# ReLU attention, then a routed layer with local and heavy attention

A Trainium2 kernel in raw Bass, and a series of changes to it. Each change is traced through the code, then its result is given.

Each engine runs its own program, and semaphores alone order them. In the first phase the tensor engine loops over 8 heads and 4 sequences: it accumulates the attention result of sequence b in bank b of `ps`, puts scores in banks 4 to 6 and uses bank 7 for the projections and for weight products, which the scalar and vector engines copy out. The vector engine's `sums` then adds the residual `xnT` to banks 0 to 3 and writes `sT`, and the phase of local windowed attention begins, with `b_project` in banks 0 and 1, `b_values` and `b_turn_probs` in banks 2 and 3, and `b_scores` in banks 4 and 5. Between the two phases eight late products of `cv` and `co` are copied into `W2C`. The routed heavy attention follows, over the rows and columns that an iterative descent selected during the first phase.

## The inputs

The reference program's inputs, by name, type and shape:

~~~text
L0_attn_x: float32 [4, 512, 128]
L0_attn_Wq: float32 [8, 128, 128]
L0_attn_Wk: float32 [8, 128, 128]
L0_attn_Wv: float32 [8, 128, 128]
L0_ffn_ln_g: float32 [128]
L0_ffn_ln_b: float32 [128]
L0_ffn_w_qkv: float32 [3072, 128]
L0_ffn_w_lo: float32 [128, 1024]
L0_ffn_rt_q: float32 [2, 128]
L0_ffn_rt_kv: float32 [2, 128]
L0_ffn_qnorm_g: float32 [2, 128]
L0_ffn_cnorm_g: float32 [2, 128]
L0_ffn_null_kv: float32 [2, 2, 16, 1, 64]
L0_ffn_w_q: float32 [2, 1024, 128]
L0_ffn_w_kv: float32 [2, 2048, 128]
L0_ffn_w_out: float32 [2, 128, 1024]
~~~

## The kernel

This version passes the check below. Parts that the changes do not touch are left out, as marked.

~~~python
from contextlib import ExitStack
import numpy as np
import concourse.bass as bass
from concourse import mybir
P = 128
B, N, D = 4, 512, 128
BLK = N // P
NB = B * BLK
HA = 8
DH = 64
H = 16
PAIRS = H // 2
W = 64
NW = N // W
ON_ACT = (3, 4)
WQ = NW - 1
G = 2
NQ, NKV = 32, 128
NITER = 20
CTX = N - W
KV_W0 = 2
KV_ROWS = (WQ - KV_W0) * B * G
Q_ROWS = WQ * B * G
Q_AT = 64
NEG = -1.0e30
TAKEN = -3.0e38
EPS = [max(4.0 * 0.7**i, 0.03) for i in range(NITER + 1)]
LOWEST = -87.33655
SCALE = DH**-0.5
UNITS = 4
F32 = mybir.dt.float32
BF16 = mybir.dt.bfloat16
ALU = mybir.AluOpType
ACT = mybir.ActivationFunctionType
AX = mybir.AxisListType
def kv_row(w, g, b):
    return (w - KV_W0) * G * B + g * B + b
def q_row(w, g, b):
    return w * G * B + g * B + b
def shape_constants():
# ... lines 41 to 48 left out
    c["cos"] = np.tile(cos.T, (P // (DH // 2), 1))
    c["sin"] = np.tile(sin.T, (P // (DH // 2), 1))
# ... lines 51 to 72 left out
    c["eps"] = np.tile(np.stack([1.0 / e, e]).astype(f)[None], (P, 1, 1))
    c["iota"] = np.tile(np.arange(1, P + 1, dtype=f), (P, 1))
# ... lines 75 to 78 left out
CONSTS = ["ident", "causal", "cos", "sin", "window", "rmask", "rinvk", "half", "eps", "iota", "own", "fold"]
def build(nc, dram, out):
    ctx = ExitStack()
    with ctx:
        def sb(name, shape, dt=F32):
            return ctx.enter_context(nc.sbuf_tensor(name, shape, dt))
        def sem(name):
            return ctx.enter_context(nc.semaphore(name))
# ... lines 87 to 115 left out
        NK = sb("NK", [P, G, H])
        NV = sb("NV", [H, G, D])
        gscr = sb("gscr", [P, D])
        RS = sb("RS", [P, CTX])
        RU = sb("RU", [P, CTX])
        RE = sb("RE", [P, CTX])
# ... lines 122 to 134 left out
        EARLY = 14848
        early = sb("early", [P, EARLY])
        STAGE = 13824
        stage = sb("stage", [P, STAGE])
        def part(region, at, shape):
            size = int(np.prod(shape))
            names = "abcdef"[:len(shape)]
            v = region[:, at:at + size]
            if len(shape) == 1:
                return v, at + size
            spec = f"p ({' '.join(names)}) -> p {' '.join(names)}"
            return v.rearrange(spec, **{n: s for n, s in zip(names, shape)}), at + size
# ... lines 147 to 152 left out
        dead_in_b = o
        GA, o = part(early, o, [HA, D])
        wvT, o = part(early, o, [HA, D])
        after_b = o
        wqk_in, o = part(early, o, [PAIRS, 2, 2, 2, DH // 2])
# ... lines 158 to 161 left out
        bv, o = part(stage, o, [PAIRS, D])
        aq, o = part(stage, o, [HA, D])
        ak, o = part(stage, o, [HA, D])
        RTk, o = part(stage, o, [B, KV_ROWS])
        RTq, o = part(stage, o, [WQ * B, Q_ROWS])
# ... lines 167 to 172 left out
        ck, o = part(stage, o, [G * PAIRS, D])
        cv, o = part(stage, o, [G * PAIRS, D])
        co, o = part(stage, o, [G * PAIRS, D])
        assert o <= STAGE, o
        stats = sb("stats", [P, NB, 6])
# ... lines 178 to 236 left out
        ps = ctx.enter_context(nc.psum_tensor("ps", [P, 8, N], F32))
# ... lines 238 to 255 left out
        prep_in = sem("prep_in")
        w_out = sem("w_out")
        w_in = sem("w_in")
        logits = sem("logits")
        r_start = sem("r_start")
# ... lines 261 to 265 left out
        v_out = sem("v_out")
        v_in = sem("v_in")
        sc_out = sem("sc_out")
        relu_in = sem("relu_in")
        diag_in = sem("diag_in")
        pv_done = sem("pv_done")
        sT_in = sem("sT_in")
        codes = sem("codes")
        qk_out = sem("qk_out")
# ... lines 275 to 329 left out
        N_CONST = len(CONSTS) - 1 + 7
        def at_least(eng, s, n):
            if not isinstance(n, int) or n > 0:
                eng.wait_ge(s, n)
        def sweep(eng, n, body):
            body(0, True, False)
            with eng.Fori(1, n - 1) as i:
                body(i, False, False)
            body(n - 1, False, True)
        def sequences(eng, body):
            body(0, 0, 0, None)
            for g in range(G):
                if g > 0:
                    body(g, 0, g * B, (g - 1, B - 1, g * B - 1))
                with eng.Fori(1, B) as b:
                    body(g, b, b + g * B, (g, b - 1, b + (g * B - 1)))
        LAST = (G - 1, B - 1, G * B - 1)
        A_STEPS = [[(m, m * P, m * P, (m + 1) * P) for m in range(BLK)],
# ... lines 348 to 350 left out
        J_GA, J_WV, J_XNT, J_XLNT, J_END = 0, 2, 4, 8, 12
        STEP_HEADS = NITER // UNITS
        NU = B * PAIRS
        NG = NU // 2
        PLACED = 2 * 2 * 16
        W2C_LATE = 8
        W2C_IN_A = 8 - W2C_LATE
        W_NULL, W_W2C = 2 * UNITS, 2 * UNITS + 1
        @block.sync
        def _(sp):
# ... lines 361 to 378 left out
            sp.dma_start(wvT, dram["WvT"]).then_inc(s_wv, 16)
            for t, name in ((cq, "cq"), (ck, "ck"), (cv, "cv"), (co, "co")):
                sp.dma_start(t, dram[name]).then_inc(s_wc, 16)
            sp.dma_start(wqk_in.rearrange("p a k h f d -> p a (k h f d)"), dram["wqk"]).then_inc(s_wqk, 16)
            def place(j, qk, a):
                sp.wait_ge(rot_in, 2 * (2 * j + qk + 1))
                for f in range(2):
                    for h in range(2):
                        at, to = W * a + DH // 2 * h, DH * h + DH // 2 * f
                        sp.dma_start(qkT[to:to + DH // 2, j % 2, qk, a, :],
                                     rot[at:at + DH // 2, qk, f, :]).then_inc(qk_placed[qk][a], 16)
# ... lines 390 to 401 left out
        def _(pool):
# ... lines 403 to 435 left out
            def head(h):
                at_least(pool, y_out, 4 * h)
                pool.tensor_copy(gscr[:], GA[:, h, :]).then_inc(g_loaded, 1)
# ... lines 439 to 445 left out
            t.then_inc(s_wq, 1)
            with pool.Fori(2, HA) as h:
                head(h)
            def add(s):
                k, qk = s % 2, s % 2
                pool.wait_ge(sT_in, 2 if s == 0 else B)
                pool.wait_ge(roped, s + 1)
                if s >= 2:
# ... lines 454 to 461 left out
            def shifted(u):
                pool.wait_ge(vB_in, u + 1)
                if u >= 2:
                    pool.wait_ge(ax_out, 2 * (u - 1))
                pool.tensor_copy(vS[0:W, u % 2], vB[0:W, u % 2])
                pool.drain()
                pool.tensor_copy(vS[W:P, u % 2, 1:BLK], vB[W:P, u % 2, 0:BLK - 1]).then_inc(vS_in, 1)
                pool.drain()
            def pick_columns(b):
                if b == 0:
                    pool.wait_ge(qcode_in, 1)
                for j in range(BLK):
                    for g in range(G):
                        r = g * B + b
                        t = pool.tensor_scalar(OHQ[:, b * BLK + j, g * W:(g + 1) * W], iota[:, 0:W],
                                               qcode[:, j, r:r + 1], None, ALU.is_equal)
                t.then_inc(ohq_in, 1)
# ... lines 479 to 504 left out
            def sequence(g, b, it, before):
                onehots(g, b, it, 1)
                onehots(g, b, it, 2)
                for k in range(3, 6):
                    onehots(g, b, it, k)
                    if k == 3 and not before:
                        pool.wait_ge(loc_in, B)
                        pool.memset(oT[:], 0.0).then_inc(oT_zero, 1)
# ... lines 513 to 520 left out
        def _(pe):
            def bank(i, n=1):
                return ps[:, i] if n == 1 else ps[:, i:i + n]
            def job(k):
                at_least(pe, prep_in, k - 3)
                return bank(4 + k % 4)
            def product(to, j, lhs, rhs):
                for k in range(4):
                    h = 8 * (j // 2) + 2 * k + j % 2
                    rows = slice(DH * (h % 2), DH * (h % 2 + 1))
                    t = pe.matmul(to[:, k * D:(k + 1) * D], lhs[rows, h // 2, :], rhs[rows, h // 2, :],
                                  start=True, stop=True)
                return t
            pe.wait_ge(s_wa, 32)
            for j in range(2):
                to = job(J_GA + j)
                for k in range(4):
                    t = pe.matmul(to[:, k * D:(k + 1) * D], aq[:, 4 * j + k, :], ak[:, 4 * j + k, :],
# ... lines 539 to 542 left out
            for j in range(2):
                to = job(J_WV + j)
                for k in range(4):
                    t = pe.transpose(to[:, k * P:(k + 1) * P], bv[:, 4 * j + k, :], ident[:])
                t.then_inc(prep_out, 1)
            for b in range(B):
                to = job(J_XNT + b)
                pe.wait_ge(s_xn, b + 1)
                for k in range(BLK):
                    t = pe.transpose(to[:, k * P:(k + 1) * P], xn[:, b * BLK + k, :], ident[:])
                t.then_inc(prep_out, 1)
            for b in range(B):
                to = job(J_XLNT + b)
                pe.wait_ge(s_xh2, b + 1)
                for k in range(BLK):
# ... lines 558 to 575 left out
            for b in range(B):
                pe.matmul(bank(b), identb[:], zerob[:], start=True, stop=False)
            def a_y(h, b, jobs=0):
                u = 4 * h + b
                pe.wait_ge(g_loaded, h + 1)
                at_least(pe, v_in, u)
                if jobs:
                    pe.wait_ge(w_in, min(jobs, W_W2C + W2C_IN_A))
                pe.matmul(bank(7), gscr[:], xnT[:, b, :], start=True, stop=True).then_inc(y_out, 1)
            def a_v(h, b):
                u = 4 * h + b
                pe.wait_ge(y_in, u + 1)
                for k in range(BLK):
                    t = pe.matmul(ps[:, 7, k * D:(k + 1) * D], xnT[:, b, k * P:(k + 1) * P],
                                  wvT[:, bass.ds(h, 1), :].rearrange("p o d -> p (o d)"), start=True, stop=True)
                t.then_inc(v_out, 1)
# ... lines 592 to 603 left out
            def a_sums(h, b, s):
                u = 4 * h + b
                if s == 0:
                    pe.wait_ge(v_in, u + 1)
                    pe.wait_ge(diag_in, u + 1)
                else:
# ... lines 610 to 613 left out
                return t
            def weights(job, prior):
                pe.wait_ge(v_in, prior)
                at_least(pe, w_in, job)
                if job == 0:
                    pe.wait_ge(s_wc, 64)
                if job == W_NULL:
                    pe.wait_ge(s_null, 1)
                    for g in range(G):
                        for p in range(PAIRS):
                            pe.matmul(ps[:, 7, g * H:(g + 1) * H], cq[:, g * PAIRS + p, :], nkb[:, g, p, :],
                                      start=(p == 0), stop=(p == PAIRS - 1))
                        for p in range(PAIRS):
                            t = pe.matmul(ps[0:H, 7, P * (g + 1):P * (g + 2)], nvb[:, g, p, :],
                                          co[:, g * PAIRS + p, :], start=(p == 0), stop=(p == PAIRS - 1))
                elif job < W_NULL:
                    t = product(bank(7), job, cq, ck)
                else:
                    t = product(bank(7), job - W_W2C, cv, co)
                t.then_inc(w_out, 1)
            def close(b):
                pe.matmul(bank(b), identb[:], zerob[:], start=False, stop=True).then_inc(pv_done, 1)
            def b_project(s):
                j, qk = divmod(s, 2)
                b, p = divmod(2 * j, PAIRS)
                if s > 0:
                    pe.wait_ge(roped, s)
                for f in range(2):
                    t = pe.matmul(bank(f), wqk[:, qk, f, p // 2, :], xlnT[:, b, :], start=True, stop=True)
                t.then_inc(qk_out, 1)
            a_y(0, 0)
            a_v(0, 0)
            def head(h, first, last):
                for b in range(UNITS):
                    nh, nb = (h, b + 1) if b < UNITS - 1 else (h + 1, 0)
                    more = not (last and b == UNITS - 1)
                    at = 2 * b + (0 if first else W_W2C)
                    jobs = (at, at + 1) if first or (last and 2 * b < W2C_IN_A) else ()
                    a_scores(h, b, 0)
                    if b > 0:
                        a_sums(h, b - 1, 2)
                    elif not first:
                        a_sums(h - 1, UNITS - 1, 2)
                    if last and b > 0:
                        close(b - 1)
                    if not more:
                        pe.wait_ge(s_wq, 1)
                        pe.wait_ge(sT_in, 2)
                        b_project(0)
                    if more:
                        a_y(nh, nb, at if (first or last) and b > 0 else 0 if first else W_NULL + 1)
                    a_scores(h, b, 1)
                    if more and jobs:
                        a_v(nh, nb)
                    a_sums(h, b, 0)
                    if jobs and more:
                        weights(jobs[0], prior=4 * h + b + 2)
                    elif more:
                        a_v(nh, nb)
                    a_scores(h, b, 2)
                    a_sums(h, b, 1)
                    if jobs and more:
                        weights(jobs[1], prior=4 * h + b + 2)
                    if first and b == UNITS - 1:
                        weights(W_NULL, prior=4 * h + b + 2)
            sweep(pe, HA, head)
            b_project(1)
            a_sums(HA - 1, UNITS - 1, 2)
            close(UNITS - 1)
            def code_columns():
                pe.wait_ge(codes, 1)
                for c in range(4):
                    n = min(P, CTX - c * P)
                    pe.transpose(ps[0:n, 4, c * KV_ROWS:(c + 1) * KV_ROWS], RE[0:KV_ROWS, c * P:c * P + n],
                                 ident[0:KV_ROWS, 0:KV_ROWS])
                rows = slice(Q_AT, Q_AT + Q_ROWS)
                pe.transpose(ps[:, 5, 0:Q_ROWS], qhalf[rows, :], ident[rows, rows]).then_inc(code_out, 1)
            def b_values(u):
                b, p = divmod(u, PAIRS)
                if u == 0:
                    pe.wait_ge(sT_in, UNITS - 1)
                if u >= 2:
                    pe.wait_ge(pT_in, 2 * (u - 1))
                for k in range(BLK):
                    t = pe.matmul(ps[:, 2, k * P:(k + 1) * P], xlnT[:, b, k * P:(k + 1) * P],
                                  wv[:, p, :], start=True, stop=True)
                t.then_inc(vB_out, 1)
            def b_scores(u):
                if u > 0:
                    pe.wait_ge(exp_in, 2 * u)
                for h in range(2):
                    pe.matmul(bank(4 + h), identb[:], windowb[:], start=True, stop=True)
                j, a = divmod(u, 2)
                for qk in range(2):
                    pe.wait_ge(qk_placed[qk][a], PLACED * (j + 1))
                qT, flat = qkT[:, j % 2, 0, a, :], qkT[:, j % 2, 1, a, :]
                kT = flat.rearrange("p (r i t) -> p r i t", r=2, t=W)
                for i in range(BLK):
                    for h, odd in ((0, 0), (1, 1), (0, 1), (1, 0)):
                        rows = slice(DH * h, DH * (h + 1))
                        w = 2 * i + odd
                        if odd or i == 0:
                            keys = kT[rows, :, i, :]
                        else:
                            keys = flat[rows, W * i:W * (i + 4)].rearrange("p (c t) -> p c t", t=W)[:, 0:4:3, :]
                        to = ps[W * odd:W * (odd + 1), 4 + h, i * P:(i + 1) * P]
                        t = pe.matmul(to.rearrange("p (c t) -> p c t", t=W), qT[rows, W * w:W * (w + 1)], keys,
                                      start=False, stop=True, skip_group_check=True)
                        if i == BLK - 1:
                            t.then_inc(sim_out[h], 1)
            def b_turn_probs(u):
                pe.wait_ge(vB_in, min(u + 2, NU))
                if u > 0:
                    pe.wait_ge(pT_in, 2 * u)
                for h in range(2):
                    pe.wait_ge(norm_in, 2 * u + h + 1)
                    for i in range(BLK):
                        t = pe.transpose(ps[:, 2 + h, i * P:(i + 1) * P], pB[:, u % 2, BLK * h + i, :], ident[:])
                    t.then_inc(pT_out, 1)
            def b_mix(u):
                pe.wait_ge(pT_in, 2 * (u + 1))
                pe.wait_ge(vS_in, u + 1)
                if u > 0:
                    pe.wait_ge(ax_in, u)
                for i in range(BLK):
                    for odd in range(2):
                        w = 2 * i + odd
                        for h in range(2):
                            rows = slice(DH * h, DH * (h + 1))
                            t = pe.matmul(ps[rows, 6, W * w:W * (w + 1)], (vB if odd else vS)[:, u % 2, i, rows],
                                          pTB[:, BLK * h + i, W * odd:W * (odd + 1)], start=True, stop=True)
                            if w == NW - 1:
                                t.then_inc(ax_out, 1)
            def b_out(u):
                b, p = divmod(u, PAIRS)
                if p == 0 and b > 0:
                    pe.wait_ge(loc_in, b)
                pe.wait_ge(ax_in, u + 1)
                pe.matmul(bank(7), bo[:, p, :], axB[:, u % 2, :], start=(p == 0), stop=(p == PAIRS - 1)).then_inc(out_done, 1)
            def pick_queries(b):
                pe.wait_ge(ohq_in, b + 1)
                if b < 2:
                    pe.wait_ge(roped, NU)
                else:
                    pe.wait_ge(qsel_in, b - 1)
                for j in range(BLK):
                    t = pe.matmul(ps[:, b % 2, j * P:(j + 1) * P], xhat[:, b * BLK + j, :],
                                  OHQ[:, b * BLK + j, :], start=True, stop=True)
                t.then_inc(qsel_out, 1)
            def late_weights(n):
                for j in (n, n + 1):
                    pe.wait_ge(w_in, W_W2C + max(j - 1, W2C_IN_A))
                    product(bank(6 + j % 2), j, cv, co).then_inc(w_out, 1)
            pe.wait_ge(v_in, UNITS * HA)
            b_values(0)
            code_columns()
            late_weights(0)
            late_weights(2)
            b_project(2)
            late_weights(4)
            late_weights(6)
            b_project(3)
            pe.wait_ge(qcode_in, 1)
            pe.wait_ge(w_in, W_W2C + 8)
            pe.wait_ge(vS_zero, 1)
            for u in range(NU):
                b_scores(u)
                if u > 0:
                    b_turn_probs(u - 1)
                if u > 1:
                    b_out(u - 2)
                if u > 0:
                    b_mix(u - 1)
                if u + 1 < NU:
                    b_values(u + 1)
                if u + 4 < NU:
                    b_project(u + 4)
                elif u + 2 >= NU:
                    at = 2 * (u + 2 - NU)
                    pick_queries(at)
                    pick_queries(at + 1)
            end = NU - 1
            pe.wait_ge(exp_in, 2 * NU)
            def gather(b, it, k):
                at_least(pe, xt_in, it * 6 + k)
                if k > 0:
                    at_least(pe, oh_in, it * 5 + k)
                n = 1 if k == 0 else (k + 3) // 2
                for c in range(n):
                    onehot = ident[:] if k == 0 else OH[:, k % 2, c, :]
                    t = pe.matmul(ps[:, 4, 0:D], onehot,
                                  xhat[:, bass.ds(b * BLK + c, 1), :].rearrange("p o d -> p (o d)"),
                                  start=(c == 0), stop=(c == n - 1))
                t.then_inc(gx_out, 1)
            def turn(it, k):
                at_least(pe, xn_in, it * 6 + k + 1)
                pe.transpose(ps[:, 4, P:2 * P], XN[:, k, :], ident[:]).then_inc(xt_out, 1)
            def expand(g, b, it, s):
                if s > 1:
                    at_least(pe, (u_act, u_dve)[s % 2], it * 4 + s // 2)
                elif s == 0:
                    at_least(pe, cout_in, it - 1)
# ... lines 816 to 829 left out
            def scores(it, w):
                k, n = max(w - 1, 0), (W if w == 0 else P)
                pe.wait_ge(xt_in, it * 6 + k + 1)
                if w == 0:
# ... lines 834 to 844 left out
            def turn_probs(it, w):
                pe.wait_ge(cnorm_in, it * WQ + w + 1)
                at_least(pe, cpT_in, it * WQ + w)
                for hg in range(4):
                    t = pe.transpose(ps[:, 3, hg * P:(hg + 1) * P], pC[:, w % 3, hg, :], ident[:])
                t.then_inc(cpT_out, 1)
            def mix(it, w):
                n = W if w == 0 else P
                pe.wait_ge(cpT_in, it * WQ + w + 1)
                at_least(pe, cax_in, it * WQ + w)
                pe.matmul(ps[:, 2, :], XN[0:n, max(w - 1, 0), :], pTC[0:n, w % 2, :],
                          start=True, stop=True).then_inc(cax_out, 1)
            def null_probs(it):
                pe.wait_ge(pn16_in, it + 1)
                for w in range(WQ):
                    t = pe.matmul(ps[0:H, 1, 256 + w * NQ:256 + (w + 1) * NQ],
                                  pn16[:, 4 * w:4 * w + 4, :].rearrange("p a b -> p (a b)"), fold[:],
                                  start=True, stop=True)
                t.then_inc(pnT_out, 1)
# ... lines 864 to 946 left out
            def spread(b):
                pe.wait_ge(ft_in, 3 * b + 3)
                at_least(pe, y_ready, b)
                for j in range(BLK):
                    to = slice(j * P, (j + 1) * P)
                    pe.matmul(ps[:, 5, to], OHS[:, b % 2, j, :], oN[:, b % 2, j, :], start=True, stop=False)
                    t = pe.matmul(ps[:, 5, to], loc[:, b, to], ident[:], start=False, stop=True)
                t.then_inc(fin_out, 1)
# ... lines 955 to 974 left out
        def _(act):
# ... lines 976 to 979 left out
            act.activation(rs3[:, 0, :], tmp3[:, 0, :], ACT.Exp, scale=-0.5).then_inc(s_ln, 1)
            def job(k):
                act.wait_ge(prep_out, k + 1)
                return ps[:, 4 + k % 4, :]
            def evacuate(j0, n, to):
                for j in range(n):
                    act.activation(to[:, 4 * j:4 * j + 4, :], job(j0 + j).rearrange("p (a b) -> p a b", b=D),
                                   ACT.Copy).then_inc(prep_in, 1)
            def by_half(to, j):
                at = 8 * (j // 2) + j % 2
                return to[:, at:at + 7:2, :]
            evacuate(J_GA, 2, GA)
            evacuate(J_WV, 2, wv)
            act.wait_ge(s_var, 2)
            act.activation(tmp3[:, 1:3, :], var3[:, 1:3, :], ACT.Ln)
            act.drain()
            act.activation(rs3[:, 1:3, :], tmp3[:, 1:3, :], ACT.Exp, scale=-0.5).then_inc(s_ln, 1)
            act.wait_ge(s_const, 16 * N_CONST)
            for b in range(B):
                act.activation(xnT[:, b, :], job(J_XNT + b), ACT.Copy).then_inc(prep_in, 1)
            for b in range(B):
                act.activation(xlnT[:, b, :], job(J_XLNT + b), ACT.Identity, bias=lnb[:, 0:1],
                               scale=lng[:, 0:1]).then_inc(prep_in, 1)
            act.activation(cgs[:], cg[:], ACT.Copy, scale=SCALE)
            act.wait_ge(r_start, 1)
            def descend(i, first=False):
                if not first:
                    act.wait_ge(r_u, i)
                act.activation(RE[:], rmask[:] if first else RU[:], ACT.Exp, scale=eps[:, 0, bass.ds(i, 1)],
                               accum_out=rsum[:])
                act.drain()
                act.activation(rln[:], rsum[:], ACT.Ln, scale=rinvk[:, 0:1]).then_inc(r_l, 1)
            def a_y(h, b):
                act.wait_ge(y_out, 4 * h + b + 1)
                act.activation(yT[:, b % 2, :], ps[:, 7, :], ACT.Copy).then_inc(y_in, 1)
            def a_relu(h, b, s):
                act.wait_ge(sc_out, 3 * (4 * h + b) + s + 1)
                n = (N, 2 * P)[s - 1]
                act.activation(simA[:, b % 2, s, 0:n], ps[:, 4 + s, 0:n], ACT.Relu,
                               scale=1.0 / N).then_inc(relu_in, 1)
            def weights(job, at=7):
                act.wait_ge(w_out, job + 1)
                blocks = ps[:, at, :].rearrange("p (a b) -> p a b", b=D)
                if job == W_NULL:
                    for g in range(G):
                        act.activation(NK[:, g, :], ps[:, 7, g * H:(g + 1) * H], ACT.Copy, scale=qg[:, g:g + 1])
                    t = act.activation(NV[:], ps[0:H, 7, P:P * (1 + G)].rearrange("p (g d) -> p g d", g=G), ACT.Copy)
                else:
                    to, gain, j = (G2, qg, job) if job < W_NULL else (W2C, cg, job - W_W2C)
                    g = j * G // 8
                    t = act.activation(by_half(to, j), blocks, ACT.Copy, scale=gain[:, g:g + 1])
                t.then_inc(w_in, 1)
            a_y(0, 0)
            def head(h, first=False, last=False, steps=False, jobs=None):
                for b in range(UNITS):
                    if not (last and b == UNITS - 1):
                        a_y(*((h, b + 1) if b < UNITS - 1 else (h + 1, 0)))
                    busy = jobs is not None and not (last and 2 * b >= W2C_IN_A)
                    a_relu(h, b, 1)
                    if busy:
                        weights(jobs + 2 * b)
                    a_relu(h, b, 2)
                    if steps:
                        descend(4 * h + b, first=(first and b == 0))
                    if busy:
                        weights(jobs + 2 * b + 1)
                if jobs == 0:
                    weights(W_NULL)
            head(0, first=True, steps=True, jobs=0)
            with act.Fori(1, STEP_HEADS) as h:
                head(h, steps=True)
            with act.Fori(STEP_HEADS, HA - 1) as h:
                head(h)
            head(HA - 1, last=True, jobs=W_W2C)
            def b_exp(u, h):
                act.wait_ge(max_in, 2 * u + h + 1)
                if h == 0 and u >= 2:
                    act.wait_ge(pT_out, 2 * (u - 1))
                for i in range(BLK):
                    at = BLK * h + i
                    t = act.activation(pB[:, u % 2, at, :], ps[:, 4 + h, i * P:(i + 1) * P], ACT.Exp,
                                       bias=nmB[:, u % 2, at:at + 1], accum_out=rsB[:, u % 2, at:at + 1])
                t.then_inc(exp_in, 1)
            def b_probs(u):
                for h in range(2):
                    act.wait_ge(pT_out, 2 * u + h + 1)
                    act.activation(pTB[:, BLK * h:BLK * (h + 1)], ps[:, 2 + h].rearrange("p (i n) -> p i n", n=P),
                                   ACT.Copy).then_inc(pT_in, 1)
            def b_mixed(u):
                act.wait_ge(ax_out, 2 * (u + 1))
                if u >= 2:
                    act.wait_ge(out_done, u - 1)
                act.activation(axB[:, u % 2, :], ps[:, 6, :], ACT.Copy).then_inc(ax_in, 1)
            def b_valued(u):
                act.wait_ge(vB_out, u + 1)
                act.activation(vB[:, u % 2], ps[:, 2, :].rearrange("p (k d) -> p k d", d=P), ACT.Copy).then_inc(vB_in, 1)
            def b_local(b):
                act.wait_ge(out_done, PAIRS * (b + 1))
                act.activation(loc[:, b, :], ps[:, 7, :], ACT.Copy).then_inc(loc_in, 1)
            act.preload_act_table_set("exp_and_others")
            b_valued(0)
            for j in range(W2C_IN_A, 8):
                weights(W_W2C + j, 6 + j % 2)
            for u in range(NU):
                if u > 0:
                    b_probs(u - 1)
                b_exp(u, 0)
                b_exp(u, 1)
                if u > 0:
                    b_mixed(u - 1)
                if u + 1 < NU:
                    b_valued(u + 1)
                if u > 1 and u % PAIRS == 1:
                    b_local(u // PAIRS - 1)
            end = NU - 1
            def gathered(it, k):
                act.wait_ge(gx_out, it * 6 + k + 1)
                act.activation(XN[:, k, :], ps[:, 4, 0:D], ACT.Copy).then_inc(xn_in, 1)
            def turned(it, k):
                act.wait_ge(xt_out, it * 6 + k + 1)
                act.activation(XT[:, k % 2, :], ps[:, 4, P:2 * P], ACT.Copy).then_inc(xt_in, 1)
            def expanded(g, it, s):
                act.wait_ge(u_out, it * 8 + s + 1)
                act.activation(U[:, :, 2 * s:2 * s + 2, :].rearrange("p w h q -> p h w q"),
                               ps[:, 0, 0:2 * WQ * NQ].rearrange("p (h w q) -> p h w q", h=2, q=NQ),
                               ACT.Copy, scale=cgs[:, g:g + 1]).then_inc(u_act, 1)
            def probs(it, w):
                n, k = (W if w == 0 else P), w % 3
                act.wait_ge(cmax_in, it * WQ + w + 1)
                for hg in range(4):
                    act.activation(pC[:, k, hg, 0:n], ps[:, 5 + k, hg * P:hg * P + n], ACT.Exp,
                                   bias=nmC[:, k, hg:hg + 1], accum_out=rsC[:, k, hg:hg + 1])
                act.activation(pnC[:, 4 * w:4 * w + 4], dnC[:, k, :], ACT.Exp).then_inc(cexp_in, 1)
            def probs_turned(it, w):
                n = W if w == 0 else P
                act.wait_ge(cpT_out, it * WQ + w + 1)
                at_least(act, cax_out, it * WQ + w - 1)
                act.activation(pTC[0:n, w % 2, :], ps[0:n, 3, :], ACT.Copy).then_inc(cpT_in, 1)
            def mixed(it, w):
                act.wait_ge(cax_out, it * WQ + w + 1)
                act.activation(axC[:, :, w, :], ps[:, 2, :].rearrange("p (h q) -> p h q", q=NQ),
                               ACT.Copy).then_inc(cax_in, 1)
            def projected(g, b, it):
                act.wait_ge(cout_out, it + 1)
                act.activation(oT[:, bass.ds(b, 1), 0, g, NQ:].rearrange("p o s -> p (o s)"), ps[:, 0, 0:NQ], ACT.Copy)
                act.activation(oT[:, bass.ds(b, 1), 1:, g, :].rearrange("p o j s -> p (o j) s"),
                               ps[:, 0, NQ:WQ * NQ].rearrange("p (j s) -> p j s", s=W),
                               ACT.Copy).then_inc(cout_in, 1)
# ... lines 1128 to 1180 left out
            def exps(b):
                act.wait_ge(y_ready, b + 1)
                at_least(act, res_in, b - 1)
                act.activation(eN[:, b % 2], yN[:, b % 2], ACT.Tanh).then_inc(e_ready, 1)
# ... lines 1185 to 1201 left out
        def _(dve):
# ... lines 1203 to 1232 left out
            dve.tensor_scalar(var3[:, 1, :], tmp3[:, 0, :], 1e-5, None, ALU.add)
            dve.tensor_scalar(var3[:, 2, :], tmp3[:, 0, :], 1e-24 / D, 2.0**40, ALU.max, ALU.mult).then_inc(s_var, 1)
            dve.wait_ge(s_ln, 2)
            rsqrt_step(1, 3)
# ... lines 1237 to 1251 left out
            dve.drain()
            dve.tensor_reduce(rsmax[:], RS[:], AX.X, ALU.max)
            dve.memset(rm[:], 0.0)
            dve.drain()
            dve.nop().then_inc(r_start, 1)
            def new_bound(i):
                dve.wait_ge(r_l, i + 1)
                dve.tensor_scalar(rna[:], rln[:], eps[:, 1, bass.ds(i, 1)], rm[:, 0:1], ALU.mult, ALU.add)
                dve.drain()
            def descend(i):
                new_bound(i - 1)
                dve.tensor_tensor(rm[:], rsmax[:], rna[:], ALU.min)
                dve.drain()
                dve.tensor_scalar(RU[:], RS[:], rna[:, 0:1], rm[:, 0:1], ALU.min, ALU.subtract).then_inc(r_u, 1)
            def pick(rows, n):
                dve.max(rm8[rows, :], RU[rows, 0:n])
                dve.drain()
                dve.match_replace(RU[rows, 0:n], rm8[rows, :], RU[rows, 0:n], TAKEN)
                dve.drain()
            def a_v(h, b):
                dve.wait_ge(v_out, 4 * h + b + 1)
                dve.tensor_copy(vN[:, b % 2], ps[:, 7, :].rearrange("p (k d) -> p k d", d=D)).then_inc(v_in, 1)
            def a_diag(h, b):
                dve.wait_ge(sc_out, 3 * (4 * h + b) + 1)
                blocks = lambda t: t.rearrange("p (m n) -> p m n", n=P)
                dve.scalar_tensor_tensor(out=blocks(simA[:, b % 2, 0, :]), in0=blocks(ps[:, 4, :]), scalar=0.0,
                                         in1=causal[:].unsqueeze(1).broadcast_to([P, BLK, P]),
                                         op0=ALU.max, op1=ALU.mult).then_inc(diag_in, 1)
            a_v(0, 0)
            def exponents():
                new_bound(NITER - 1)
                dve.tensor_scalar(RU[:], RS[:], rna[:, 0:1], 0.0, ALU.subtract, ALU.min)
                dve.drain()
                dve.tensor_scalar(RU[:], RU[:], 1.0 / EPS[NITER], LOWEST, ALU.mult, ALU.max)
                dve.drain()
            def number():
# ... lines 1288 to 1299 left out
            def sums(b):
                dve.wait_ge(pv_done, b + 1)
                dve.tensor_tensor(sT[:, b, :], ps[:, b, :], xnT[:, b, :], ALU.add).then_inc(sT_in, 1)
            PICK_UNITS = (HA - 1 - STEP_HEADS) * UNITS
            assert NKV // 8 == 2 * PICK_UNITS
            def head(h, first=False, steps=False, picks=False, last=False):
                for b in range(UNITS):
                    a_diag(h, b)
                    if picks:
                        pick(slice(0, KV_ROWS), CTX)
                    if not (last and b == UNITS - 1):
                        a_v(*((h, b + 1) if b < UNITS - 1 else (h + 1, 0)))
                    if steps and not (first and b == 0):
                        descend(4 * h + b)
                    if picks:
                        pick(slice(0, KV_ROWS), CTX)
                        if b % (UNITS * PICK_UNITS // (NQ // 8) // UNITS) == 0:
                            pick(qrows, W)
                    if last:
# ... lines 1319 to 1325 left out
            exponents()
            with dve.Fori(STEP_HEADS, HA - 1) as h:
                head(h, picks=True)
            head(HA - 1, last=True)
            def b_rope(s):
                k = s % 2
                dve.wait_ge(qk_out, s + 1)
                if s >= 2:
                    dve.wait_ge(rot_in, 2 * (s - 1))
                for to, table in ((rc, cos), (rs, sin)):
                    t = dve.tensor_tensor(to[:, k], ps[:, 0:2], table[:].unsqueeze(1).broadcast_to([P, 2, N]), ALU.mult)
                t.then_inc(roped, 1)
            dve.wait_ge(w_in, W_NULL + 1)
            b_rope(0)
            b_rope(1)
            sums(UNITS - 1)
            b_rope(2)
            dve.wait_ge(code_out, 1)
# ... lines 1344 to 1361 left out
            def b_max(u):
                for h in range(2):
                    dve.wait_ge(sim_out[h], 2 * (u + 1))
                    dve.tensor_reduce(nmB[:, u % 2, BLK * h:BLK * (h + 1)], ps[:, 4 + h].rearrange("p (i n) -> p i n", n=P),
                                      AX.X, ALU.max, negate=True).then_inc(max_in, 1)
            def b_norm(u, h):
                at = slice(BLK * h, BLK * (h + 1))
                dve.wait_ge(exp_in, 2 * u + h + 1)
                dve.reciprocal(riB[:, at], rsB[:, u % 2, at])
                dve.drain()
                dve.tensor_tensor(pB[:, u % 2, at], pB[:, u % 2, at],
                                  riB[:, at].unsqueeze(2).broadcast_to([P, BLK, P]), ALU.mult).then_inc(norm_in, 1)
            dve.wait_ge(pv_done, B)
            def picked(b):
                if b == 0:
                    dve.wait_ge(qk_placed[1][1], PLACED * NG)
                dve.wait_ge(qsel_out, b + 1)
                dve.tensor_copy(qsel[:, :, b, :].rearrange("p g (j s) -> p g j s", s=W),
                                ps[:, b % 2, :].rearrange("p (j g s) -> p g j s", g=G, s=W)).then_inc(qsel_in, 1)
# ... lines 1381 to 1392 left out
            def expanded(g, it, s):
                dve.wait_ge(u_out, it * 8 + s + 1)
                dve.tensor_scalar(U[:, :, 2 * s:2 * s + 2, :].rearrange("p w h q -> p h w q"),
                                  ps[:, 1, 0:2 * WQ * NQ].rearrange("p (h w q) -> p h w q", h=2, q=NQ),
                                  cgs[:, g:g + 1], None, ALU.mult).then_inc(u_dve, 1)
# ... lines 1398 to 1408 left out
            def maxima(g, b, it, w):
# ... lines 1410 to 1413 left out
                dve.tensor_reduce(nm, ps[:, 5 + k, :].rearrange("p (h n) -> p h n", n=P)[:, :, 0:n], AX.X,
                                  ALU.max, negate=True)
                dve.drain()
                dve.tensor_tensor(nm, nm, null, ALU.min)
# ... lines 1418 to 1429 left out
            def probs_turned(it, w):
                n = W if w == 0 else P
                dve.wait_ge(cpT_out, it * WQ + w + 1)
                at_least(dve, cax_out, it * WQ + w - 1)
                dve.tensor_copy(pTC[0:n, w % 2, :], ps[0:n, 3, :]).then_inc(cpT_in, 1)
            def spread_null(it):
                dve.drain()
                dve.tensor_tensor(pnall[:], pnC[:], riC[:], ALU.mult)
                dve.drain()
                at_least(dve, pnT_out, it)
                dve.tensor_tensor(pn16[:], pnall[:].unsqueeze(2).broadcast_to([P, WQ * 4, 4]),
                                  own[:, 0:4].unsqueeze(1).broadcast_to([P, WQ * 4, 4]),
                                  ALU.mult).then_inc(pn16_in, 1)
            def null_turned(it):
                dve.wait_ge(pnT_out, it + 1)
                dve.tensor_copy(pnT[:], ps[0:H, 1, 256:256 + WQ * NQ]).then_inc(pnT_in, 1)
# ... lines 1446 to 1478 left out
            def mean(b):
                dve.wait_ge(fin_out, b + 1)
                at_least(dve, sy_ready, b - 1)
                dve.tensor_tensor(yN[:, b % 2], ps[:, 5, :].rearrange("p (j n) -> p j n", j=BLK),
                                  rcnt[:, :, b:b + 1].broadcast_to([P, BLK, D]), ALU.mult).then_inc(y_ready, 1)
# ... lines 1484 to 1497 left out
def kernel(L0_attn_x, L0_attn_Wq, L0_attn_Wk, L0_attn_Wv, L0_ffn_ln_g, L0_ffn_ln_b, L0_ffn_w_qkv, L0_ffn_w_lo,
# ... lines 1499 to 1508 left out
    arrays = {
# ... lines 1510 to 1515 left out
        "rt_q": a(L0_ffn_rt_q).T, "rt_kv": a(L0_ffn_rt_kv).T,
        "cq": grouped(a(L0_ffn_w_q)), "ck": grouped(kv[:, :inner]), "cv": grouped(kv[:, inner:]),
        "co": grouped(a(L0_ffn_w_out).transpose(0, 2, 1)),
        "null": null.reshape(2, G, PAIRS, P).transpose(3, 0, 1, 2),
        **shape_constants(),
# ... lines 1521 to 1523 left out
    dram = {k[3:]: nc.dram_tensor(k, v.shape, mybir.dt.from_np(v.dtype), kind="ExternalInput").ap()
            for k, v in arrays.items()}
    out = nc.dram_tensor("out", (B, N, D), F32, kind="ExternalOutput").ap()
# ... lines 1527 to 1530 left out
~~~

## The check

Each version is built for the chip and then run in the instruction-level simulator with its race detector on. The run must end, and the outputs must be finite and agree with the reference within bounds. A version can fail by a data race (a PSUM bank conflict among them), a semaphore race, a deadlock, NaN or inf, wrong values, a read of memory that it has not written, or a refusal by the build. The simulator fills memory that was never written with NaN and refuses most reads of bytes that still belong to an earlier tile.

## Change 1, to the kernel above

~~~diff
--- before.py
+++ after.py
@@ -691,7 +691,7 @@
             def b_values(u):
                 b, p = divmod(u, PAIRS)
                 if u == 0:
-                    pe.wait_ge(sT_in, UNITS - 1)
+                    pe.wait_ge(sT_in, B)
                 if u >= 2:
                     pe.wait_ge(pT_in, 2 * (u - 1))
                 for k in range(BLK):
~~~

The wait on `sT_in` ahead of the first `b_values` matmuls on the tensor engine now asks for `B` increments rather than `UNITS - 1`. Two things are to be checked: whether `sums(UNITS - 1)` can raise `sT_in` to `B` without work that the tensor engine issues only after `b_values(0)`, and whether `sums(2)` has read bank 2 of `ps` before `b_values(0)` overwrites it.

On the vector engine `sums(UNITS - 1)` follows `dve.wait_ge(w_in, W_NULL + 1)`, `b_rope(0)` and `b_rope(1)`. The first needs `w_in` at 9, which jobs 0 to 8 of the first head supply. The ropes need `qk_out` at 1 and 2, from `b_project(0)` in the last head and `b_project(1)` after the sweep; the latter waits only for `b_rope(0)`. `sums(3)` itself waits for `pv_done` at 4, raised by `close(UNITS - 1)`. All of this stands ahead of `b_values(0)` on the tensor engine, and `b_rope(2)`, which needs the later `b_project(2)`, comes after `sums(UNITS - 1)`. The fourth increment, which the Pool's `add` also awaits, therefore arrives while the tensor engine stands at the wait.

`sums(2)` reads `ps[:, b, :]` with b = 2 and raises `sT_in` on completion. Each of the four sequences raises it once, so a count of `B` = 4 includes sequence 2. `b_values(0)` writes bank 2 only behind that count, so the read is over.

Verdict: it passes the check.

Result: the version passed the check.

## Change 2, on top of change 1

~~~diff
--- before.py
+++ after.py
@@ -768,11 +768,11 @@
             b_values(0)
             code_columns()
             late_weights(0)
+            b_project(2)
             late_weights(2)
-            b_project(2)
+            b_project(3)
             late_weights(4)
             late_weights(6)
-            b_project(3)
             pe.wait_ge(qcode_in, 1)
             pe.wait_ge(w_in, W_W2C + 8)
             pe.wait_ge(vS_zero, 1)
@@ -1017,9 +1017,9 @@
                 n = (N, 2 * P)[s - 1]
                 act.activation(simA[:, b % 2, s, 0:n], ps[:, 4 + s, 0:n], ACT.Relu,
                                scale=1.0 / N).then_inc(relu_in, 1)
-            def weights(job, at=7):
+            def weights(job):
                 act.wait_ge(w_out, job + 1)
-                blocks = ps[:, at, :].rearrange("p (a b) -> p a b", b=D)
+                blocks = ps[:, 7, :].rearrange("p (a b) -> p a b", b=D)
                 if job == W_NULL:
                     for g in range(G):
                         act.activation(NK[:, g, :], ps[:, 7, g * H:(g + 1) * H], ACT.Copy, scale=qg[:, g:g + 1])
@@ -1078,8 +1078,8 @@
                 act.activation(loc[:, b, :], ps[:, 7, :], ACT.Copy).then_inc(loc_in, 1)
             act.preload_act_table_set("exp_and_others")
             b_valued(0)
-            for j in range(W2C_IN_A, 8):
-                weights(W_W2C + j, 6 + j % 2)
+            for job in range(W_W2C + W2C_IN_A, W_W2C + 8):
+                weights(job)
             for u in range(NU):
                 if u > 0:
                     b_probs(u - 1)
~~~

`b_project(2)` and `b_project(3)` move earlier among the `late_weights` calls, and the scalar engine's `weights` loses its `at` argument and always reads bank 7. Two things are to be checked: whether `roped` can reach the count that `b_project(3)` awaits before `late_weights(4)` is issued, and whether each `product` in `late_weights` lands in the bank of `ps` that `weights` copies to `W2C`.

`b_project(3)` waits for `roped` at 3, raised by `b_rope(2)`. That needs `qk_out` at 3, which `b_project(2)` gives right after `late_weights(0)`, and `rot_in` at 2, the count `place` takes for step 0; the printed waits of `add(0)` are `sT_in` 2 and `roped` 1. The late products raise only `w_out`, so this place holds.

With `W2C_IN_A` = 0 and `W_W2C` = 9, `late_weights(0)` sends j = 0 to bank 6 and j = 1 to bank 7. Both wait for `w_in` at `W_W2C + max(j - 1, W2C_IN_A)`, which is 9 and already reached with `W_NULL`. The product of j = 0 brings `w_out` to 10. The scalar engine's `weights(9)` waits for exactly 10 and now reads `ps[:, 7, :]`, while the four matmuls of j = 1 write bank 7. No wait separates them, and the Trainium skill's page "PSUM — Partial Sum Buffer" calls two engines on one bank and quadrant a collision.

`weights` also never copies bank 6, so `W2C` would be wrong, but values are compared only at the end.

Verdict: it fails with a data race.

Result: the version failed with a data race.

~~~text
PsumBankConflict: PSUM bank conflict (core 0): Activation READ(ps) and the earlier PE WRITE(ps) both use PSUM bank 7, partitions 0-31, and nothing orders them: the earlier instruction is PE instruction #781 and engine Activation is only synchronized with PE instructions through #777. Two engines may not access one 2048-byte PSUM bank within the same 32-partition quadrant at the same time, reads included and whether or not their bytes overlap (here partitions 0-127 on PE and 0-127 on Activation): the bank is one single-ported RAM per partition and the hardware does not arbitrate. On trn2 the NEFF runs to completion and NRT reports TRAINIUM_NC_ERROR_TYPE_PSUM_COLLISION (NRT_EXEC_COMPLETED_WITH_ERR, code 1004), a colliding read can return corrupted data and a colliding Activation or DVE write is mostly dropped; measured for every pairing of a PE write, an Activation read or write and a DVE read or write in one block, clean across quadrants and across banks. Order the two with a semaphore wait, or put them on different banks. (neuron-cc's scheduler fences such pairs, in a pass concourse does not run; Tile serializes the accesses to each PSUM bank.)
[cut]
~~~

## Change 3, on top of change 1

~~~diff
--- before.py
+++ after.py
@@ -761,18 +761,16 @@
                                   OHQ[:, b * BLK + j, :], start=True, stop=True)
                 t.then_inc(qsel_out, 1)
             def late_weights(n):
-                for j in (n, n + 1):
-                    pe.wait_ge(w_in, W_W2C + max(j - 1, W2C_IN_A))
-                    product(bank(6 + j % 2), j, cv, co).then_inc(w_out, 1)
-            pe.wait_ge(v_in, UNITS * HA)
+                for job in range(W_W2C + W2C_IN_A + n, W_W2C + W2C_IN_A + n + 2):
+                    weights(job, prior=UNITS * HA)
             b_values(0)
             code_columns()
             late_weights(0)
+            b_project(2)
             late_weights(2)
-            b_project(2)
+            b_project(3)
             late_weights(4)
             late_weights(6)
-            b_project(3)
             pe.wait_ge(qcode_in, 1)
             pe.wait_ge(w_in, W_W2C + 8)
             pe.wait_ge(vS_zero, 1)
@@ -1017,9 +1015,9 @@
                 n = (N, 2 * P)[s - 1]
                 act.activation(simA[:, b % 2, s, 0:n], ps[:, 4 + s, 0:n], ACT.Relu,
                                scale=1.0 / N).then_inc(relu_in, 1)
-            def weights(job, at=7):
+            def weights(job):
                 act.wait_ge(w_out, job + 1)
-                blocks = ps[:, at, :].rearrange("p (a b) -> p a b", b=D)
+                blocks = ps[:, 7, :].rearrange("p (a b) -> p a b", b=D)
                 if job == W_NULL:
                     for g in range(G):
                         act.activation(NK[:, g, :], ps[:, 7, g * H:(g + 1) * H], ACT.Copy, scale=qg[:, g:g + 1])
@@ -1078,8 +1076,8 @@
                 act.activation(loc[:, b, :], ps[:, 7, :], ACT.Copy).then_inc(loc_in, 1)
             act.preload_act_table_set("exp_and_others")
             b_valued(0)
-            for j in range(W2C_IN_A, 8):
-                weights(W_W2C + j, 6 + j % 2)
+            for job in range(W_W2C + W2C_IN_A, W_W2C + 8):
+                weights(job)
             for u in range(NU):
                 if u > 0:
                     b_probs(u - 1)
~~~

The late weight products go through the tensor engine's `weights` into bank 7, the scalar engine reads that bank, the standalone `v_in` wait goes, and two `b_project` calls move earlier. Two things are to be checked: whether `w_in` and `v_in` order every reuse of bank 7 after its last read, and whether `roped` can reach 3 before the tensor engine passes `b_project(3)`.

In the ReLU heads bank 7 is written last by `a_v(7, 3)`, and the vector engine's copy of it brings `v_in` to 32. The tensor engine's `weights` waits for `v_in` at `prior` = 32 and for `w_in` at `job`. Job 9 needs 9, reached with the copies of `W_NULL`; job 10 needs 10, raised by the scalar engine's `weights(9)` after its read of `ps[:, 7, :]`; the same step repeats up to job 16. `b_out` stands behind `pe.wait_ge(w_in, W_W2C + 8)`, a count of 17. The deleted wait was already met: `a_sums(7, 3, 0)` passes `pe.wait_ge(v_in, u + 1)` with u = 31. Each of these reuses of bank 7 follows the read before it.

`b_project(3)` needs the `roped` of `b_rope(2)`, which follows `sums(UNITS - 1)` and so needs `pv_done` 4 from `close(UNITS - 1)`. It also needs `qk_out` 3 from `b_project(2)`, now after `late_weights(0)`, and `rot_in` 2, where `add(0)` prints waits for `sT_in` 2 and `roped` 1 only. Nothing here awaits `late_weights(4)`, so 3 is reached.

Verdict: it passes the check.

Result: the version passed the check.

## Change 4, on top of change 3

~~~diff
--- before.py
+++ after.py
@@ -691,7 +691,7 @@
             def b_values(u):
                 b, p = divmod(u, PAIRS)
                 if u == 0:
-                    pe.wait_ge(sT_in, B)
+                    pe.wait_ge(sT_in, UNITS - 1)
                 if u >= 2:
                     pe.wait_ge(pT_in, 2 * (u - 1))
                 for k in range(BLK):
~~~

The wait on `sT_in` in `b_values(0)` asks for `UNITS - 1` increments instead of `B`. Two things are to be checked: whether `sums(2)` has finished reading bank 2 of `ps` before `b_values(0)` writes it, and whether `sums(UNITS - 1)` has finished reading bank 3 before `b_turn_probs(0)` writes it.

`sums(b)` reads bank b and raises `sT_in` once. The vector engine issues `sums(UNITS - 1)` after `head(HA - 1, last=True)`, `b_rope(0)` and `b_rope(1)`, so it gives the fourth increment, and a count of 3 stands for sequences 0, 1 and 2. `b_values(0)` writes only `ps[:, 2, ...]`, behind that count. `sums(3)` can still be reading at that time, but in bank 3, which is another bank. Bank 2 is safe.

After `close(UNITS - 1)` the tensor engine writes banks 0 and 1 in `b_project`, 2 in `b_values`, 4 and 5 in `code_columns` and `b_scores`, and 7 in `weights`. Its first write to bank 3 is `b_turn_probs(0)` with h = 1, at u = 1. Before that loop it passes `b_project(3)`, which waits for `roped` at 3. The third increment comes from `b_rope(2)`, printed directly after `sums(UNITS - 1)`, and the Trainium skill's page "PSUM — Partial Sum Buffer" states that the vector engine's queue is strict FIFO. `b_scores(0)` also waits for `qk_placed[1][0]`, for which `place` needs `rot_in` at 4, and `add(1)` waits for `sT_in` at `B`. The read of bank 3 is over by then.

Verdict: it passes the check.

Result: the version passed the check.

## Change 5, on top of change 3

~~~diff
--- before.py
+++ after.py
@@ -766,11 +766,11 @@
             b_values(0)
             code_columns()
             late_weights(0)
+            late_weights(2)
             b_project(2)
-            late_weights(2)
-            b_project(3)
             late_weights(4)
             late_weights(6)
+            b_project(3)
             pe.wait_ge(qcode_in, 1)
             pe.wait_ge(w_in, W_W2C + 8)
             pe.wait_ge(vS_zero, 1)
@@ -1015,9 +1015,9 @@
                 n = (N, 2 * P)[s - 1]
                 act.activation(simA[:, b % 2, s, 0:n], ps[:, 4 + s, 0:n], ACT.Relu,
                                scale=1.0 / N).then_inc(relu_in, 1)
-            def weights(job):
+            def weights(job, at=7):
                 act.wait_ge(w_out, job + 1)
-                blocks = ps[:, 7, :].rearrange("p (a b) -> p a b", b=D)
+                blocks = ps[:, at, :].rearrange("p (a b) -> p a b", b=D)
                 if job == W_NULL:
                     for g in range(G):
                         act.activation(NK[:, g, :], ps[:, 7, g * H:(g + 1) * H], ACT.Copy, scale=qg[:, g:g + 1])
~~~

`b_project(2)` moves after `late_weights(2)` and `b_project(3)` after `late_weights(6)`, and the scalar engine's `weights` takes a bank argument `at` with default 7. Two things are to be checked: whether the bank that `weights` reads for each late job is the one its product was written to, and whether `qk_out` still reaches every count `b_rope` needs before the tensor engine waits on `qcode_in`.

The tensor engine's `late_weights` calls `weights(job, prior=UNITS * HA)` for jobs 9 to 16, and that branch is `product(bank(7), job - W_W2C, cv, co)`. On the scalar engine the loop `for job in range(W_W2C + W2C_IN_A, W_W2C + 8)` calls `weights(job)` with one argument, so `at` is 7 and `blocks` is bank 7. The calls in `head` pass one argument too. The copy waits for `w_out` at job + 1, and the next product waits for `w_in` at its own job number, so each copy to `W2C` reads its own product.

`b_project(0)` and `b_project(1)` bring `qk_out` to 2; the moved calls bring it to 3 and 4, still ahead of `pe.wait_ge(qcode_in, 1)`. They wait for `roped` 2 and 3, given by `b_rope(1)` and `b_rope(2)` on `qk_out` 2 and 3. The products now ahead of them need `v_in` 32 and `w_in`; the scalar engine supplies `w_in` after `vB_out` 1 and `w_out`, with no wait on `qk_out` or `roped`. `b_rope(0)` to `b_rope(3)` all find their counts of `qk_out`, and no circle forms.

Verdict: it passes the check.

Result: the version passed the check.
